# A change to a kernel

A Trainium2 kernel in raw Bass for eight cores. Each change is traced through the code before it is run; then its result is given, and at the end why.

## The inputs

From the reference program:

~~~python
kernel_name = 'mk_seq_preln_d1_jaxref_1024_e7882f'
def setup_inputs(seed: int = 0):
    np.random.seed(seed)
    _w = jnp.asarray
    def _L0_attn_setup():
        import jax, jax.numpy as jnp
        import numpy as np
        import math
        EMBED_DIM = 1024
        NUM_HEADS = 16
        NUM_KV_HEADS = 16
        DEPTH = 12
        HEAD_DIM = EMBED_DIM // NUM_HEADS // 2
        LAMBDA_INIT = 0.8 - 0.6 * math.exp(-0.3 * DEPTH)
        EPS = 1e-05
        THETA = 0.0001
        def rope(q):
            b, s, h, d = q.shape
            pos = jnp.arange(s, dtype=jnp.float32)[:, None]
            freq = 1.0 / THETA ** (2.0 * jnp.arange(d // 2, dtype=jnp.float32) / d)
            ang = pos * freq
            cos = jnp.cos(ang)[None, :, None, :].astype(q.dtype)
            sin = jnp.sin(ang)[None, :, None, :].astype(q.dtype)
            qr = q.reshape(b, s, h, d // 2, 2)
            q0, q1 = (qr[..., 0], qr[..., 1])
            out = jnp.stack([q0 * cos - q1 * sin, q0 * sin + q1 * cos], axis=-1)
            return out.reshape(q.shape)
        key = jax.random.key(seed)
        ks = jax.random.split(key, 10)
        d = EMBED_DIM
        sd = 1.0 / math.sqrt(d)
        return {'x': jax.random.normal(ks[0], (1, 2048, d), dtype=jnp.float32), 'Wq': jax.random.normal(ks[1], (d, d), dtype=jnp.float32) * sd, 'Wk': jax.random.normal(ks[2], (d, d), dtype=jnp.float32) * sd, 'Wv': jax.random.normal(ks[3], (d, d), dtype=jnp.float32) * sd, 'Wo': jax.random.normal(ks[4], (d, d), dtype=jnp.float32) * sd, 'lambda_q1': jax.random.normal(ks[5], (HEAD_DIM,), dtype=jnp.float32) * 0.1, 'lambda_k1': jax.random.normal(ks[6], (HEAD_DIM,), dtype=jnp.float32) * 0.1, 'lambda_q2': jax.random.normal(ks[7], (HEAD_DIM,), dtype=jnp.float32) * 0.1, 'lambda_k2': jax.random.normal(ks[8], (HEAD_DIM,), dtype=jnp.float32) * 0.1, 'subln_g': jnp.ones((2 * HEAD_DIM,), dtype=jnp.float32)}
    _L0_attn_in = _L0_attn_setup()
    def _L0_ffn_setup():
        import jax, jax.numpy as jnp
        import numpy as np
        B, S, D, E = (4, 4096, 1024, 8)
        key = jax.random.key(seed)
        ks = jax.random.split(key, 6)
        scale = 1.0 / np.sqrt(D)
        return {'tokens': jax.random.normal(ks[0], (B, S, D), dtype=jnp.float32), 'gate_w': jax.random.normal(ks[1], (D, E), dtype=jnp.float32) * scale, 'w0': jax.random.normal(ks[2], (D, D), dtype=jnp.float32) * scale, 'b0': jax.random.normal(ks[3], (D,), dtype=jnp.float32) * 0.01, 'w1': jax.random.normal(ks[4], (D, D), dtype=jnp.float32) * scale, 'b1': jax.random.normal(ks[5], (D,), dtype=jnp.float32) * 0.01}
    _L0_ffn_in = _L0_ffn_setup()
    _d = {
        "L0_attn_x": _L0_attn_in["x"],
        "L0_attn_Wq": _L0_attn_in["Wq"],
        "L0_attn_Wk": _L0_attn_in["Wk"],
        "L0_attn_Wv": _L0_attn_in["Wv"],
        "L0_attn_Wo": _L0_attn_in["Wo"],
        "L0_attn_lambda_q1": _L0_attn_in["lambda_q1"],
        "L0_attn_lambda_k1": _L0_attn_in["lambda_k1"],
        "L0_attn_lambda_q2": _L0_attn_in["lambda_q2"],
        "L0_attn_lambda_k2": _L0_attn_in["lambda_k2"],
        "L0_attn_subln_g": _L0_attn_in["subln_g"],
        "L0_ffn_gate_w": _L0_ffn_in["gate_w"],
        "L0_ffn_w0": _L0_ffn_in["w0"],
        "L0_ffn_b0": _L0_ffn_in["b0"],
        "L0_ffn_w1": _L0_ffn_in["w1"],
        "L0_ffn_b1": _L0_ffn_in["b1"],
    }
    _x0 = _d["L0_attn_x"]
    _d["L0_attn_x"] = jax.random.normal(jax.random.fold_in(jax.random.key(seed), 1), (4, 4096, 1024), dtype=_x0.dtype)
    del _x0
    return _d
~~~

## The kernel

This version passes the check below. Parts that the changes do not touch are left out, as marked.

~~~python
import numpy as np
import ml_dtypes
import concourse.bass as bass
import concourse.mybir as mybir
from concourse.bass_utils import run_bass_kernel_spmd
from contextlib import ExitStack
F32 = mybir.dt.float32
BF16 = mybir.dt.bfloat16
I32 = mybir.dt.int32
AF = mybir.ActivationFunctionType
ALU = mybir.AluOpType
AX = mybir.AxisListType
B, S, D = 4, 4096, 1024
QT = 2048
NT = 32
NCH = 8
LAMBDA_INIT = 0.8 - 0.6 * float(np.exp(-3.6))
EPS = 1e-5
SCALE = float(1.0 / np.sqrt(32.0))
NU = 32
US = 2 * NT
NTL = NU * US
RING = 12
GROUP = 4
XB = 8
# ... lines 26 to 32 stand in the diff
        self.n = 0
    def up(self, by=1):
        self.n += by
        return self.n
def unit_order():
    order = [(p, qc) for p in range(4) for qc in range(3)]
    order += [(p, qc) for qc in range(2) for p in (4, 5)]
    order += [(p, qc) for qc in range(2) for p in (6, 7)]
# ... lines 41 to 80 left out
def burst_of(u, ls):
    slot, r = ls // 8, ls % 8
    places = (3, 4, 7) if slot == 3 and norm_of(u) else BURSTS
    return (slot, places.index(r)) if u < NU and r in places else (None, None)
def tail_slot(u, k):
    for c in range(3):
        if 0 <= 8 * u + k - TAIL_AT[c] < 34:
            return c, 8 * u + k - TAIL_AT[c]
    return None, None
# ... lines 90 to 102 left out
def part_of(u, ls):
    slot, b = burst_of(u, ls)
# ... lines 105 to 116 left out
def value_order():
    values, sums, k, g = [], [], 0, 0
    for i in range(NTL + US):
        u, ls = i // US, i % US
# ... lines 121 to 145 left out
def use_numbers():
    use, rot = {}, {}
    def add(label):
# ... lines 149 to 169 left out
        for ls in range(US):
# ... lines 171 to 179 left out
USE, ROT, FIRST_MAIN, FIRST_END = use_numbers()
VALUES, SUMS = value_order()
def stored_all(kind, q, b):
    return 32 * sum(1 for k, r in ROT.items() if k[:2] == (kind, q) and r % 2 == b)
def square_set(q, ev):
    if q == 0:
        return ((0, None), (0, ("n", 0, 0)), (1, None))[ev]
    return ((0, ("n", 0, 1) if q == 1 else ("n", q - 1, 2)),
            (1, ("n", 0, 2) if q == 1 else ("n", q - 1, 1)),
            (0, ("n", q, 0)))[ev]
def build_program():
    nc = bass.Bass("TRN2", target_bir_lowering=False)
    def din(name, shape, dt=F32):
        return nc.dram_tensor(name, shape, dt, kind="ExternalInput").ap()
    def dint(name, shape, dt=BF16):
        return nc.dram_tensor(name, shape, dt, kind="Internal").ap()
# ... lines 196 to 205 left out
    gvec_d = din("gvec", [128, 1])
    lamv_d = din("lamv", [1, 128])
# ... lines 208 to 210 left out
    identf_d = din("identf", [128, 128])
    ones32_d = din("ones32", [128, 32], BF16)
    blk8_d = din("blk8", [128, 32], BF16)
    out_d = nc.dram_tensor("out", [QT, D], F32, kind="ExternalOutput").ap()
    K_s = dint("K_s", [4, 2, 128, S])
    Q_s = dint("Q_s", [4, 2, 128, QT])
    V_s = dint("V_s", [8, 128, NT * 128])
# ... lines 218 to 220 left out
    def sem(name):
        return st.enter_context(nc.semaphore(name))
# ... lines 223 to 226 left out
    s_cst = sem("s_cst")
# ... lines 228 to 230 left out
    s_wk = sem("s_wk")
    s_wq = sem("s_wq")
    s_wv = sem("s_wv")
# ... lines 234 to 238 left out
    s_h = sem("s_h")
    s_tr = sem("s_tr")
    s_ht = sem("s_ht")
    s_pu = sem("s_pu")
    s_pe = sem("s_pe")
    s_re = sem("s_re")
    s_rt = sem("s_rt")
    s_sqt = sem("s_sqt")
    s_sqv = sem("s_sqv")
    s_kst = [[sem(f"s_kst{q}_{b}") for b in range(2)] for q in range(4)]
    s_qst = [[sem(f"s_qst{q}_{b}") for b in range(2)] for q in range(4)]
    s_vst = [[sem(f"s_vst{q}_{b}") for b in range(2)] for q in range(4)]
    s_mp = sem("s_mp")
    s_ml = sem("s_ml")
    s_ms = sem("s_ms")
    s_mr = sem("s_mr")
    s_mst = sem("s_mst")
    s_kz = sem("s_kz")
# ... lines 257 to 262 stand in the diff
    s_zb = sem("s_zb")
    s_xy = sem("s_xy")
    s_zf = sem("s_zf")
    s_cu = sem("s_cu")
    s_cl = sem("s_cl")
    s_cr = sem("s_cr")
    s_can = sem("s_can")
# ... lines 270 to 289 left out
    identb = sb(st, "identb_s", [128, 128], BF16)
    identf = sb(st, "identf_s", [128, 128], F32)
    ones32 = sb(st, "ones32_s", [128, 32], BF16)
    blk8 = sb(st, "blk8_s", [128, 32], BF16)
    ones8 = sb(st, "ones8", [8, 512], BF16)
    gvec = sb(st, "gvec_s", [128, 1], F32)
    gg = sb(st, "gg_s", [128, 1], F32)
    lamv = sb(st, "lamv_s", [128, 128], F32)
# ... lines 298 to 300 left out
    mx = sb(st, "mx", [32, 16], F32)
# ... lines 302 to 304 left out
    rst = sb(st, "rst", [128, 16], F32)
    rsp = sb(st, "rsp", [128, 32], F32)
    Kb = [sb(st, f"Kb{i}", [128, S], BF16) for i in range(3)]
# ... lines 308 to 310 left out
    Vb = [sb(st, f"Vb{i}", [128, NT * 128], BF16) for i in range(2)]
    Qb = [[sb(st, f"Qb{i}_{m}", [128, 512], BF16) for m in range(2)] for i in range(3)]
    xs = sb(st, "xs", [128, 512], F32)
    asum = sb(st, "asum", [128, 512], F32)
    zt = sb(st, "zt", [128, 512], F32)
# ... lines 316 to 318 left out
    zm = sb(st, "zm", [128, 16], F32)
    zl = sb(st, "zl", [128, 16], F32)
    zi = sb(st, "zi", [128, 16], F32)
    zrep = zt
    hbs = ExitStack()
    hb = [sb(hbs, f"hb{i}", [128, D], BF16) for i in range(2)]
# ... lines 325 to 342 left out
    tec = sb(p1, "tec", [128, 512], F32)
    tes = sb(p1, "tes", [128, 512], F32)
    tos = sb(p1, "tos", [128, 512], F32)
    toc = sb(p1, "toc", [128, 512], F32)
    Est = [sb(p1, f"Est{i}", [128, 512], BF16) for i in range(2)]
    Ost = [sb(p1, f"Ost{i}", [128, 512], BF16) for i in range(2)]
    sqe = sb(p1, "sqe", [128, 512], BF16)
    sqo = sb(p1, "sqo", [128, 512], BF16)
    sqA = [sb(p1, f"sqA{i}", [128, 512], BF16) for i in range(4)]
    sqB = [sb(p1, f"sqB{i}", [128, 512], BF16) for i in range(4)]
# ... lines 353 to 377 left out
    trb = [ps(pro, f"trb{i}", [128, 1024], BF16) for i in range(2)]
# ... lines 379 to 398 left out
    def taken_before(label):
# ... lines 400 to 405 left out
        return USE[LAST_OUT[2 + n] if n < 6 else LAST[n - 6]] + 1
# ... lines 407 to 410 left out
    def sync_program(sp):
        def load_tile(t):
            if t >= XB:
                sp.wait_ge(s_h, t - XB + 1)
            sp.dma_start(out=xb[t % XB][:, :], in_=x_d[t * 128:(t + 1) * 128, :]
                         ).then_inc(s_xld[t % XB], 16)
        load_tile(0)
# ... lines 418 to 429 stand in the diff
                    sp.dma_start(out=dst[:, i * 1024:(i + 1) * 1024],
                                 in_=src[:, i * 1024:(i + 1) * 1024]).then_inc(s_tab[i], 16)
        def load_keys(u, m):
# ... lines 433 to 440 stand in the diff
            if ks >= 3:
                sp.wait_ge(s_smm, key_end(ks - 3))
            for hd in range(2):
                m8 = 4 * (p % 2) + 2 * hd + m
                for e in range(2):
                    r = 64 * hd + 16 * e
                    sp.dma_start(out=Kb[b][r:r + 16, :], in_=K_s[q, e, m8 * 16:m8 * 16 + 16, :]
                                 ).then_inc(s_kld[b], 16)
        def load_values(u):
            vs, p = value_seq(u), unit(u)[0]
            for i in range(2):
                sp.wait_ge(s_vst[p // 2][i], 128)
            if vs >= 2:
                sp.wait_ge(s_satt, value_end(vs - 2))
            sp.dma_start(out=Vb[vs % 2][:, :], in_=V_s[p, :, :]).then_inc(s_vld[vs % 2], 16)
        def load_queries(u):
            p, qc = unit(u)
            q, b = p // 2, u % 3
            for i in range(2):
                if stored_all("q", q, i) > 0:
                    sp.wait_ge(s_qst[q][i], stored_all("q", q, i))
            if u >= 3:
                sp.wait_ge(s_smm, US * (u - 2))
            for m in range(2):
                for hd in range(2):
                    m8 = 4 * (p % 2) + 2 * hd + m
                    for e in range(2):
                        r = 64 * hd + 16 * e
                        sp.dma_start(out=Qb[b][m][r:r + 16, :],
                                     in_=Q_s[q, e, m8 * 16:m8 * 16 + 16, qc * 512:qc * 512 + 512]
                                     ).then_inc(s_qld[b], 16)
        def load_shifts(u):
            p = unit(u)[0]
            q, b = p // 2, u % 3
            sp.wait_ge(s_mst, 16 * (q + 1))
            for m in range(2):
                for hd in range(2):
                    m8 = 4 * (p % 2) + 2 * hd + m
                    sp.dma_start(out=Qb[b][m][64 * hd + 32:64 * hd + 33, :],
                                 in_=M_s[q, m8:m8 + 1, :]).then_inc(s_qld[b], 16)
        def load_chunk(c):
            n = NCH if c < 3 else NCH - 1
            for b in range(2):
                sp.wait_ge(s_ast[c][b], chunk_stored(c, b, NU - 1 if c < 3 else NU - 2))
            if c == 0:
                sp.wait_ge(s_w2, 16)
            else:
                sp.wait_ge(s_pu, USE[("wo", c - 1, 3, 1)] + 1)
            sp.dma_start(out=attT.rearrange("p (g t) -> p g t", g=NCH)[:, 0:n, :],
                         in_=attn_v[:, 0:n, c * 512:(c + 1) * 512]).then_inc(s_atl, 16)
            for t in range(4):
                if c >= 1:
# ... lines 493 to 499 stand in the diff
            load_queries(u)
            if new:
                load_values(u)
            load_shifts(u)
            if new:
                load_keys(u, 1)
            if u in CHUNK_AT:
                load_chunk(CHUNK_AT[u])
        load_chunk(3)
        for t in range(4):
            for h in range(2):
                sp.wait_ge(s_y, 28 + 2 * t + h + 1)
                sp.dma_start(out=out_d[3 * 512 + t * 128:3 * 512 + t * 128 + 128, h * 512:h * 512 + 512],
                             in_=zb[t][:, h * 512:h * 512 + 512]).then_inc(s_fin[t], 16)
        for t in range(4):
            sp.wait_ge(s_out[t], 48)
            sp.wait_ge(s_fin[t], 32)
    def tensor_program(te):
        te.wait_ge(s_idb, 16)
        def open_use(label):
            if taken_before(label) > 0:
                te.wait_ge(s_pe, taken_before(label))
            return bank_of(label)
        def project(label, lo, hi):
            kind, q = label[0], label[1]
# ... lines 525 to 527 left out
            if kind == "v":
                for n in range(2 * lo, 2 * hi):
                    tl, cc = n // NCH, n % NCH
                    tok = cc * S + (2 * label[2] + tl) * 128
                    mm = te.matmul(bank.rearrange("p (r t c) -> p r t c", r=2, t=2)[:, :, tl, :],
# ... lines 533 to 535 left out
            else:
                c, e = label[2], label[3]
                w = wk if kind == "k" else wq
                for cc in range(lo, hi):
                    mm = te.matmul(bank[:, :], w[:, cc * 256 + e * 128:cc * 256 + e * 128 + 128],
                                   hT[:, cc * S + c * 512:cc * S + c * 512 + 512],
                                   start=(cc == 0), stop=(cc == NCH - 1), skip_group_check=True)
            if hi == NCH:
                mm.then_inc(s_pu, 1)
        def norms(q, ev):
            bank = open_use(("n", q, ev))
            sq = (sqA, sqB)[square_set(q, ev)[0]]
            c0 = 4 if ev == 1 else 0
            te.wait_ge(s_sqv, ROT[("q", q, 3) if ev == 2 else ("k", q, c0 + 3)] + 1)
            for j in range(4):
                mm = te.matmul(bank[32 * j:32 * j + 32, :], blk8[:, :], sq[j][:, :],
# ... lines 552 to 566 stand in the diff
            if part == 0:
# ... lines 568 to 573 stand in the diff
            elif part >= 2:
                project(("v", 0, 2 * c + part - 2), 0, NCH)
            if c == 4 and part == 1:
                te.wait_ge(s_cst, 80)
                norms(0, 0)
                norms(0, 2)
        norms(0, 1)
        te.wait_ge(s_pe, FIRST_MAIN)
        def score_tile(i):
            u, m, j = i // US, i // NT % 2, i % NT
# ... lines 584 to 591 stand in the diff
                r = 64 * hd
                for kh in range(2):
                    k0 = j * 128 + kh * 64
                    mm = te.matmul(psS[kh * 64:kh * 64 + 64, p * 1024 + hd * 512:p * 1024 + hd * 512 + 512],
                                   Kb[ks % 3][r:r + 64, k0:k0 + 64], Qb[u % 3][m][r:r + 64, :],
                                   start=True, stop=True, tile_position=(r, kh * 64))
            mm.then_inc(s_smm, 1)
        def value_tile(k):
# ... lines 600 to 608 stand in the diff
                for hd in range(2):
                    mm = te.matmul(bank[hd * 64:hd * 64 + 64, :],
                                   Vb[vs % 2][r:r + 64, j * 128 + hd * 64:j * 128 + hd * 64 + 64],
                                   pt[r:r + 64, p0 + hd * 512:p0 + hd * 512 + 512],
                                   start=(j == 0), stop=(j == NT - 1), tile_position=(r, hd * 64),
                                   skip_group_check=True)
            mm.then_inc(s_satt, 1)
        def sum_tiles(g):
            k = GROUP * g
            n, j = k // NT, k % NT
# ... lines 619 to 621 left out
            for q in range(GROUP):
                p0 = (k + q) % RING * 1024
                for hd in range(2):
                    c0 = 64 * (q % 2) + 32 * hd
                    mm = te.matmul(psZ[c0:c0 + 32, :], ones32[:, :],
# ... lines 627 to 629 left out
            mm.then_inc(s_zb, 1)
        def out_proj(label, lo, hi):
# ... lines 632 to 636 left out
            for cc in range(lo, hi):
                mm = te.matmul(bank[:, :], attT[:, cc * 512 + t * 128:cc * 512 + t * 128 + 128],
# ... lines 639 to 642 left out
        def turn_h2(label, lo, hi):
# ... lines 644 to 647 left out
            for j in range(lo // 2, hi // 2):
                f = (4 * a + j) * 128
                mm = te.transpose(bank[:, j * 128:j * 128 + 128], h2[t % 2][:, f:f + 128], identf[:, :])
            if hi == NCH:
                mm.then_inc(s_pu, 1)
        def gate(label, lo, hi):
# ... lines 654 to 659 left out
            for cc in range(lo, hi):
                mm = te.matmul(bank[:, 0:8], h2f[t % 2][:, cc * 128:cc * 128 + 128],
# ... lines 662 to 665 left out
        def expert(label, lo, hi):
# ... lines 667 to 670 left out
            for cc in range(lo, hi):
                mm = te.matmul(bank[:, :], h2T[t][:, cc * 128:cc * 128 + 128],
# ... lines 673 to 676 left out
        def side(label, lo, hi):
            kind = label[0]
# ... lines 679 to 688 left out
        for i in range(NTL + US):
            u, ls = i // US, i % US
# ... lines 691 to 701 left out
        def last_proj(t, h, lo, hi):
            bank = bank_of(("wo", 3, t, h))
            for cc in range(lo, hi):
                mm = te.matmul(bank[:, :], attT[:, cc * 512 + t * 128:cc * 512 + t * 128 + 128],
# ... lines 706 to 708 left out
        def turn_last(t):
            te.wait_ge(s_h2, 12 + t + 1)
            for a, bank in ((0, psX), (1, psY)):
# ... lines 712 to 715 left out
                for j in range(4):
                    f = (4 * a + j) * 128
                    mm = te.transpose(bank[:, j * 128:j * 128 + 128], h2[t % 2][:, f:f + 128],
# ... lines 719 to 741 left out
    def vector_program(ve):
        dv = Count()
        def step(inst):
            inst.then_inc(s_dv, 1)
            ve.wait_ge(s_dv, dv.up())
        def inverse_root(y, x, a):
            step(ve.tensor_scalar(y.bitcast(I32), x.bitcast(I32), -0.5, ROOT_BITS, op0=ALU.mult,
                                  op1=ALU.add))
            for _ in range(3):
                step(ve.scalar_tensor_tensor(a, y, -0.5, y, op0=ALU.mult, op1=ALU.mult))
                step(ve.tensor_tensor(a, a, x, op=ALU.mult))
                step(ve.scalar_tensor_tensor(y, a, 1.5, y, op0=ALU.add, op1=ALU.mult))
# ... lines 754 to 780 left out
        def rotate(label):
            kind, q, c, e = label
# ... lines 783 to 793 left out
            else:
                ve.tensor_tensor(tos[:, :], bank[:, :], sn, op=ALU.mult)
                ve.tensor_tensor(toc[:, :], bank[:, :], cs, op=ALU.mult).then_inc(s_pe, 1)
        def keep_values(label):
            _, q, vt = label
            ve.wait_ge(s_pu, USE[label] + 1)
            if vt >= 2:
                ve.wait_ge(s_vst[q][vt % 2], 16 * (vt // 2))
            elif q >= 1:
                ve.wait_ge(s_vst[q - 1][vt % 2], 128)
            ve.tensor_copy(vst[vt % 2][:, :], bank_of(label)[:, :]).then_inc(s_pe, 1)
        def largest(q, ev):
            label = ("n", q, ev)
            ve.wait_ge(s_pu, USE[label] + 1)
            ve.reduce_max(red[:, :], bank_of(label)[:, :], axis=AX.X).then_inc(s_pe, 1)
            ve.wait_ge(s_pe, USE[label] + 1)
            for j in range(4):
                i = ve.tensor_copy(mx[:, 4 * ev + j:4 * ev + j + 1], red[32 * j:32 * j + 32, :])
            step(i)
        def shift_product():
            ve.reduce_max(mx[:, 12:13], mx[:, 0:8], axis=AX.X)
            step(ve.reduce_max(mx[:, 13:14], mx[:, 8:12], axis=AX.X))
            ve.tensor_tensor(mx[:, 14:15], mx[:, 12:13], mx[:, 13:14], op=ALU.mult).then_inc(s_mp, 1)
        def shift_row(q):
            ve.wait_ge(s_ms, q + 1)
            if q >= 1:
# ... lines 820 to 836 stand in the diff
                continue
# ... lines 838 to 853 stand in the diff
                ve.wait_ge(s_can, n // 2)
            ve.wait_ge(s_zb, (n + 1) * NT // GROUP)
            ve.transpose(zt[:, :], psZ[:, :]).then_inc(s_zf, 1)
            ve.wait_ge(s_zf, n + 1)
        def take_values(n):
            ve.wait_ge(s_satt, (n + 1) * NT)
            step(ve.tensor_copy(xs[:, :], psX[:, :]))
            ve.tensor_tensor(asum[:, :], xs[:, :], psY[:, :], op=ALU.add).then_inc(s_xy, 1)
        def invert():
            zt3 = zt.rearrange("p (b r) -> p b r", r=32)
            step(ve.tensor_tensor(zr[0:64, :], zt3[0:64, :, 0], zt3[64:128, :, 0], op=ALU.add))
            step(ve.reciprocal(zr[0:64, :], zr[0:64, :]))
# ... lines 866 to 872 left out
        def first_map(u):
            ve.wait_ge(s_xy, 2 * u + 1)
            step(ve.tensor_tensor(t1[u % 2][:, :], asum[:, :], zrep[:, :], op=ALU.mult))
        def second_map(u):
            ve.wait_ge(s_xy, 2 * u + 2)
            step(ve.tensor_tensor(xs[:, :], asum[:, :], zrep[:, :], op=ALU.mult))
            step(ve.scalar_tensor_tensor(t1[u % 2][:, :], xs[:, :], lamneg[:, 0:1], t1[u % 2][:, :],
                                         op0=ALU.mult, op1=ALU.add))
        def turn_squares(u):
            step(ve.tensor_tensor(xs[:, :], t1[u % 2][:, :], t1[u % 2][:, :], op=ALU.mult))
            step(ve.transpose(zt[:, :], xs[:, :]))
        def mean_square(u):
            step(ve.reduce_sum(zp[:, :], zt.rearrange("p (b r) -> p b r", r=32)[:, :, :], axis=AX.X))
            for g in range(4):
                h0 = 64 * (g // 2)
# ... lines 888 to 900 stand in the diff
                ve.wait_ge(s_ast[qc][u % 2], chunk_stored(qc, u % 2, u - 2))
            dst = anbuf[u % 2][:, :]
            if u == NU - 1:
                ve.wait_ge(s_pu, USE[("wo", 2, 3, 1)] + 1)
                dst = attT[:, (NCH - 1) * 512:NCH * 512]
            ve.scalar_tensor_tensor(dst, t1[u % 2][:, :], gg[:, 0:1], zrep[:, :],
                                    op0=ALU.mult, op1=ALU.mult).then_inc(s_can, 1)
        def add_residual(label):
            _, c, t, h = label
            ve.wait_ge(s_pu, USE[label] + 1)
            ve.wait_ge(s_x1l[t], 16 * (c + 1))
            ve.tensor_tensor(x1[t][:, h * 512:h * 512 + 512], bank_of(label)[:, :],
                             x1[t][:, h * 512:h * 512 + 512], op=ALU.add).then_inc(s_pe, 1)
        def keep_turned(label):
            _, c, t, a = label
            ve.wait_ge(s_pu, USE[label] + 1)
            if 4 * c + t >= 2:
                ve.wait_ge(s_h2t, 2 * (4 * c + t - 2) + a + 1)
            ve.tensor_copy(h2f[t % 2][:, a * 512:a * 512 + 512], bank_of(label)[:, :]
                           ).then_inc(s_pe, 1)
        def keep_logits(label):
            _, c, t = label
            ve.wait_ge(s_pu, USE[label] + 1)
            ve.tensor_copy(lg[:, 8 * t:8 * t + 8], bank_of(label)[:, 0:8]).then_inc(s_pe, 1)
        def keep_expert(label):
# ... lines 926 to 931 left out
            ve.tensor_tensor(zb[t][:, h * 512:h * 512 + 512], bank_of(label)[:, :],
                             bbc[e][:, h * 512:h * 512 + 512], op=ALU.add).then_inc(s_pe, 1)
        def take(label):
            kind = label[0]
# ... lines 936 to 941 left out
            elif kind == "t":
                keep_turned(label)
            elif kind == "g":
                keep_logits(label)
            else:
                keep_expert(label)
        def stats2(c, t):
            ve.wait_ge(s_pe, USE[("wo", c, t, 1)] + 1)
            ve.bn_stats(bst[:, 0:6], x1[t][:, 0:512])
            step(ve.bn_stats(bst[:, 6:12], x1[t][:, 512:1024]))
            step(ve.bn_aggr(mv[:, 2 * t:2 * t + 2], bst[:, 0:12]))
# ... lines 953 to 959 stand in the diff
                ve.wait_ge(s_pu, USE[("t", ct[0], ct[1], 1)] + 1)
            ve.tensor_scalar(h2[t % 2][:, :], x1[t][:, :], mv[:, 2 * t:2 * t + 1], rst[:, 4 + t:5 + t],
                             op0=ALU.subtract, op1=ALU.mult).then_inc(s_h2, 1)
        def first_choice(c):
            lg3 = lg.rearrange("p (t e) -> p t e", e=8)
            ve.wait_ge(s_pe, USE[("g", c, 3)] + 1)
            step(ve.reduce_max(gs[:, 0:4], lg3, axis=AX.X))
            m1 = gs[:, 0:4].unsqueeze(2).to_broadcast([128, 4, 8])
            ve.tensor_tensor(lgd.rearrange("p (t e) -> p t e", e=8)[:, :, :], lg3, m1,
                             op=ALU.subtract).then_inc(s_g1, 1)
            ve.tensor_tensor(gs[:, 4:8], lg3[:, :, 0], gs[:, 0:4], op=ALU.is_equal)
            step(ve.tensor_tensor(lgm.rearrange("p (t e) -> p t e", e=8)[:, :, :], lg3, m1,
# ... lines 972 to 992 left out
        def add_expert(c, e, t):
            dst = (x1[t], zb[t])[e]
# ... lines 995 to 1016 left out
        for i in range(NTL + US):
            u, ls = i // US, i % US
            if ls == 1 and u >= 1:
                take_sums(2 * u - 1)
            if ls == 33 and u < NU:
                take_sums(2 * u)
            if ls == 3 and u >= 1:
                take_values(2 * u - 1)
            if ls == 35 and u < NU:
                take_values(2 * u)
            label, lo, hi = part_of(u, ls)
# ... lines 1028 to 1033 stand in the diff
                invert()
                spread(zq)
            if ls == 8 and u >= 1:
                second_map(u - 1)
# ... lines 1038 to 1044 stand in the diff
            if u < NU and ls == NORM_STEP and norm_of(u):
                largest(norm_of(u)[0], norm_of(u)[1])
                if norm_of(u)[1] == 2:
                    shift_product()
            if ls == 28 and u >= 1:
                finish_unit(u - 1)
            if ls == 31 and u < NU and norm_of(u) and norm_of(u)[1] == 2:
                shift_row(norm_of(u)[0])
        def stats_last(t):
            ve.wait_ge(s_pe, USE[("wo", 3, t, 1)] + 1)
            ve.bn_stats(bst[:, 0:6], x1[t][:, 0:512])
            step(ve.bn_stats(bst[:, 6:12], x1[t][:, 512:1024]))
# ... lines 1057 to 1059 left out
        def add_half(t, h):
# ... lines 1061 to 1064 left out
            ve.scalar_tensor_tensor(zb[t][:, f], zb[t][:, f], gs[:, 36 + t:37 + t], x1[t][:, f],
                                    op0=ALU.mult, op1=ALU.add).then_inc(s_y, 1)
# ... lines 1067 to 1089 left out
    def scalar_program(sc):
        def lambda_exps():
            sc.wait_ge(s_lam, 1)
            sc.activation(lamr[:, 2:3], lamr[:, 0:1], AF.Exp)
            sc.activation(lamr[:, 3:4], lamr[:, 1:2], AF.Exp).then_inc(s_lam, 1)
        def rstd(t):
            a = t % XB
            sc.wait_ge(s_var, t + 1)
            sc.activation(rsp[:, 24 + a:25 + a], rsp[:, a:a + 1], AF.Ln).then_inc(s_lnl, 1)
# ... lines 1099 to 1101 left out
        def normalize(t):
            a, b = t % XB, t % 2
            sc.wait_ge(s_nmr, t + 1)
            if t >= 2:
                sc.wait_ge(s_tr, t - 1)
            sc.activation(hb[b][:, :], xb[a][:, :], AF.Identity, bias=rsp[:, 16 + a:17 + a],
                          scale=rsp[:, 8 + a:9 + a]).then_inc(s_h, 1)
        def keep_turned(t):
            sc.wait_ge(s_tr, t + 1)
            sc.copy(hT_v[:, :, t * 128:(t + 1) * 128],
                    trb[t % 2].rearrange("p (c f) -> p c f", c=NCH)[:, :, :]).then_inc(s_ht, 1)
# ... lines 1113 to 1124 stand in the diff
            sc.wait_ge(s_mp, q + 1)
# ... lines 1126 to 1137 stand in the diff
            sc.wait_ge(s_g2, c + 1)
            sc.activation(gs[:, 40:44], gs[:, 16:20], AF.Exp).then_inc(s_ge, 1)
        def tanh_half(c, e, t):
            sc.wait_ge(s_pe, USE[("e", c, e, t, 1)] + 1)
            if c == 3:
                sc.wait_ge(s_h2t, 32)
            elif e == 0 and t < 2:
                sc.wait_ge(s_pu, USE[("t", c, t + 2, 1)] + 1)
            else:
                sc.wait_ge(s_y, 8 * c + 4 * e + t - 1)
            sc.activation(tanh_of(c, e, t)[:, :], zb[t][:, :], AF.Tanh, scale=0.5).then_inc(s_sil, 1)
# ... lines 1149 to 1156 left out
        sc.wait_ge(s_pe, FIRST_MAIN)
        for i in range(NTL + US):
            u, ls = i // US, i % US
            p, r = i % 2, i % RING
            if i < NTL:
                sc.wait_ge(s_smm, i + 1)
                if i >= RING and (i - RING) % GROUP == 0:
                    sc.wait_ge(s_zb, (i - RING) // GROUP + 1)
# ... lines 1165 to 1170 stand in the diff
            if b == 1 and tail_slot(u, slot)[0] is not None:
                between(*tail_slot(u, slot))
        def normalize_last(t):
            sc.wait_ge(s_v2, t + 1)
            sc.activation(rst[:, 8 + t:9 + t], rst[:, t:t + 1], AF.Ln).then_inc(s_l2, 1)
            sc.activation(mv[:, 8 + t:9 + t], mv[:, 2 * t:2 * t + 1], AF.Identity, scale=-1.0
                          ).then_inc(s_nm, 1)
            sc.wait_ge(s_l2, t + 1)
            sc.activation(rst[:, 4 + t:5 + t], rst[:, 8 + t:9 + t], AF.Exp, scale=-0.5
# ... lines 1180 to 1182 left out
            sc.activation(rst[:, 12 + t:13 + t], mv[:, 8 + t:9 + t], AF.Identity,
                          scale=rst[:, 4 + t:5 + t]).then_inc(s_nm, 1)
# ... lines 1185 to 1189 left out
            sc.activation(h2[t % 2][:, :], x1[t][:, :], AF.Identity, bias=rst[:, 12 + t:13 + t],
                          scale=rst[:, 4 + t:5 + t]).then_inc(s_h2, 1)
# ... lines 1192 to 1212 left out
    def gpsimd_program(gp):
        def load_weight(kind, q):
            dst, src, done = {"k": (wk, wk_d, s_wk), "q": (wq, wq_d, s_wq), "v": (wv, wv_d, s_wv)}[kind]
            if q >= 1:
                last = {"k": ("k", q - 1, 7, 1), "q": ("q", q - 1, 3, 1), "v": ("v", q - 1, 15)}
                gp.wait_ge(s_pu, USE[last[kind]] + 1)
            gp.dma_start(out=dst.rearrange("p (c f) -> p c f", c=NCH)[:, :, :],
                         in_=src.rearrange("(c p) f -> p c f", p=128)[:, :, q * 256:q * 256 + 256]
                         ).then_inc(done, 16)
        for kind in "kqv":
            load_weight(kind, 0)
        for b in range(3):
            gp.memset(Kb[b][:, :], 1.0)
            for m in range(2):
                i = gp.memset(Qb[b][m][:, :], 0.0)
        i.then_inc(s_kz, 1)
        stored = [None, None]
        def rotate(kind, q, c):
# ... lines 1231 to 1241 stand in the diff
            for e, src in ((0, Est[b]), (1, Ost[b])):
                gp.dma_start(out=dram[q, e, :, c * 512:c * 512 + 512], in_=src[:, :]
# ... lines 1244 to 1249 stand in the diff
            sq = (sqA, sqB)[square_set(q, ev)[0]][c % 4]
            gp.tensor_tensor(sqe[:, :], Est[b][:, :], Est[b][:, :], op=ALU.mult)
            gp.tensor_tensor(sqo[:, :], Ost[b][:, :], Ost[b][:, :], op=ALU.mult).then_inc(s_sqt, 1)
            gp.wait_ge(s_sqt, r + 1)
            gp.tensor_tensor(sq[:, :], sqe[:, :], sqo[:, :], op=ALU.add).then_inc(s_sqv, 1)
            gp.wait_ge(s_sqv, r + 1)
        def store_values(q, vt):
            b = vt % 2
            gp.wait_ge(s_pe, USE[("v", q, vt)] + 1)
            gp.dma_start(out=V_s.rearrange("r p f -> p r f")[:, 2 * q:2 * q + 2, vt * 256:vt * 256 + 256],
                         in_=vst[b].rearrange("p (r f) -> p r f", r=2)[:, :, :]
                         ).then_inc(s_vst[q][b], 16)
        def store_row(q):
# ... lines 1263 to 1275 stand in the diff
            gp.wait_ge(s_can, u + 1)
            gp.dma_start(out=attn_s[p * 128:(p + 1) * 128, qc * 512:qc * 512 + 512],
                         in_=anbuf[u % 2][:, :]).then_inc(s_ast[qc][u % 2], 16)
        def load_last_weights():
            gp.wait_ge(s_pe, USE[("v", 3, 15)] + 1)
            for i in range(2):
                gp.wait_ge(s_vst[3][i], 128)
                gp.wait_ge(s_kst[3][i], 128)
                gp.wait_ge(s_qst[3][i], 64)
            gp.wait_ge(s_mst, 64)
            for dst, src in ((wo, wo_d), (wT[0], w0_d), (wT[1], w1_d)):
                gp.dma_start(out=dst.rearrange("p (c f) -> p c f", c=NCH)[:, :, :],
                             in_=src.rearrange("(c p) f -> p c f", p=128)).then_inc(s_w2, 16)
            for dst, src in ((bbc[0], b0_d), (bbc[1], b1_d)):
                gp.dma_start(out=dst[:, :], in_=src[0:1, :].partition_broadcast(128)).then_inc(s_w2, 16)
            gp.dma_start(out=gwf.rearrange("p (c e) -> p c e", c=NCH)[:, :, :],
                         in_=gw_d.rearrange("(c p) e -> p c e", p=128)).then_inc(s_w2, 16)
        def cast_turned(c, t, a):
            if c < 3:
                gp.wait_ge(s_pe, USE[("t", c, t, a)] + 1)
            else:
                gp.wait_ge(s_te, 2 * t + a + 1)
            if c >= 1 and a == 0:
                gp.wait_ge(s_pu, USE[("e", c - 1, 1, t, 1)] + 1)
# ... lines 1300 to 1358 left out
def kernel(L0_attn_x, L0_attn_Wq, L0_attn_Wk, L0_attn_Wv, L0_attn_Wo,
# ... lines 1360 to 1364 left out
    lamv = np.concatenate([f32(L0_attn_lambda_q1), f32(L0_attn_lambda_k1),
# ... lines 1366 to 1368 left out
    shared = {
# ... lines 1370 to 1373 left out
        "gvec": np.tile(f32(L0_attn_subln_g), 2).reshape(128, 1), "lamv": lamv,
        "identb": ident.astype(ml_dtypes.bfloat16), "identf": ident,
        "ones32": np.ones((128, 32), dtype=np.float32).astype(ml_dtypes.bfloat16),
        "blk8": np.tile(np.kron(np.eye(8, dtype=np.float32), np.ones((16, 1), dtype=np.float32)),
# ... lines 1378 to 1398 left out
~~~

## The check

Each version is built for the chip and then run in the instruction-level simulator with its race detector on. The run must end, and the outputs must be finite and agree with the reference within bounds. A version can fail by a data race, a semaphore race, a deadlock, NaN or inf, wrong values, a read of memory that it has not written, or a refusal by the build. The simulator fills memory that was never written with NaN and refuses most reads of bytes that still belong to an earlier tile.

## Change 1, to the kernel above

~~~diff
--- before.py
+++ after.py
@@ -26,7 +26,10 @@
 BURSTS = (2, 4, 7)
 CUTS = (0, 3, 6, NCH)
 NORM_STEP = 25
-ROOT_STEP = 20
+EARLY = (4, 8)
+ROOT_STEPS = (22, 25)
+ROOT_STEP = 24
+NEWTON_FROM = 15
 ROOT_BITS = float(0x5F3759DF)
 class Count:
     def __init__(self):
@@ -257,6 +260,7 @@
     s_kld = [sem(f"s_kld{i}") for i in range(3)]
     s_qld = [sem(f"s_qld{i}") for i in range(3)]
     s_vld = [sem(f"s_vld{i}") for i in range(2)]
+    s_q0 = sem("s_q0")
     s_smm = sem("s_smm")
     s_se = sem("s_se")
     s_satt = sem("s_satt")
@@ -418,12 +422,16 @@
         sp.dma_start(out=identb[:, :], in_=identb_d[:, :]).then_inc(s_idb, 16)
         for t in range(1, 4):
             load_tile(t)
-        for dst, src in ((identf, identf_d), (ones32, ones32_d),
-                         (blk8, blk8_d), (gvec, gvec_d)):
-            sp.dma_start(out=dst[:, :], in_=src[:, :]).then_inc(s_cst, 16)
-        sp.dma_start(out=lamv[:, :], in_=lamv_d[0:1, :].partition_broadcast(128)).then_inc(s_cst, 16)
         for t in range(4, NT):
+            if t in (4, 5, 7):
+                sp.wait_ge({4: s_wk, 5: s_wq, 7: s_wv}[t], 16)
             load_tile(t)
+            if t == 9:
+                for dst, src in ((identf, identf_d), (ones32, ones32_d),
+                                 (blk8, blk8_d), (gvec, gvec_d)):
+                    sp.dma_start(out=dst[:, :], in_=src[:, :]).then_inc(s_cst, 16)
+                sp.dma_start(out=lamv[:, :], in_=lamv_d[0:1, :].partition_broadcast(128)
+                             ).then_inc(s_cst, 16)
             if t % 4 == 0 and t < 20:
                 i = t // 4 - 1
                 for dst, src in ((cosT, cos_d), (sinT, sin_d)):
@@ -433,8 +441,6 @@
             ks = key_seq(u, m)
             p = unit(u)[0]
             q, b = p // 2, ks % 3
-            if ks == 0:
-                sp.wait_ge(s_kz, 1)
             for i in range(2):
                 if stored_all("k", q, i) > 0:
                     sp.wait_ge(s_kst[q][i], stored_all("k", q, i))
@@ -493,7 +499,24 @@
                     sp.wait_ge(s_y, 8 * (c - 1) + 4 + t + 1)
                 r = c * 512 + t * 128
                 sp.dma_start(out=x1[t][:, :], in_=x_d[r:r + 128, :]).then_inc(s_x1l[t], 16)
-        for u in range(NU):
+        def load_first():
+            load_queries(0)
+            sp.wait_ge(s_kz, 1)
+            early = 7 * 512
+            for f, n in ((slice(0, early), 1), (slice(early, S), 0)):
+                for i in range(2):
+                    sp.wait_ge(s_kst[0][i], stored_all("k", 0, i) - 32 * n * (i == ROT[("k", 0, 7)] % 2))
+                for hd in range(2):
+                    for e in range(2):
+                        r = 64 * hd + 16 * e
+                        sp.dma_start(out=Kb[0][r:r + 16, f],
+                                     in_=K_s[0, e, 32 * hd:32 * hd + 16, f]).then_inc(s_kld[0], 16)
+                for i in range(2):
+                    sp.wait_ge(s_vst[0][i], 128 - 16 * n)
+                sp.dma_start(out=Vb[0][:, f], in_=V_s[0, :, f]).then_inc(s_vld[0], 16)
+            load_keys(0, 1)
+        load_first()
+        for u in range(1, NU):
             new = FRESH[u]
             if new:
                 load_keys(u, 0)
@@ -552,15 +575,17 @@
                                start=True, stop=True, tile_position=(0, 32 * j),
                                skip_group_check=True)
             mm.then_inc(s_pu, 1)
+        def turn_tile(t):
+            te.wait_ge(s_h, t + 1)
+            if t >= 2:
+                te.wait_ge(s_ht, t - 1)
+            for c in range(NCH):
+                mm = te.transpose(trb[t % 2][:, c * 128:(c + 1) * 128],
+                                  hb[t % 2][:, c * 128:(c + 1) * 128], identb[:, :])
+            mm.then_inc(s_tr, 1)
         for t in range(NT + 4):
-            if t < NT:
-                te.wait_ge(s_h, t + 1)
-                if t >= 2:
-                    te.wait_ge(s_ht, t - 1)
-                for c in range(NCH):
-                    mm = te.transpose(trb[t % 2][:, c * 128:(c + 1) * 128],
-                                      hb[t % 2][:, c * 128:(c + 1) * 128], identb[:, :])
-                mm.then_inc(s_tr, 1)
+            if t < NT and t not in EARLY:
+                turn_tile(t)
             c, part = t // 4 - 1, t % 4
             if c < 0:
                 continue
@@ -568,6 +593,8 @@
                 te.wait_ge(s_ht, 4 * c + 4)
                 project(("k", 0, c, 0), 0, NCH)
                 project(("k", 0, c, 1), 0, NCH)
+                if t in EARLY:
+                    turn_tile(t)
             elif part == 1 and c < 4:
                 project(("q", 0, c, 0), 0, NCH)
                 project(("q", 0, c, 1), 0, NCH)
@@ -584,8 +611,12 @@
             p = i % 2
             ks = key_seq(u, m)
             if j == 0:
-                te.wait_ge(s_kld[ks % 3], 64 * (ks // 3 + 1))
-                te.wait_ge(s_qld[u % 3], 192 * (u // 3 + 1))
+                te.wait_ge(s_kld[ks % 3], 64 * (ks // 3 + 1 + (ks % 3 == 0 and i > 0)))
+                te.wait_ge(s_qld[u % 3], 192 * (u // 3 + 1) - 64 * (u % 3 == 0))
+                if i == 0:
+                    te.wait_ge(s_q0, 1)
+            if i == 28:
+                te.wait_ge(s_kld[0], 128)
             if i >= 2:
                 te.wait_ge(s_se, i - 1)
             for hd in range(2):
@@ -600,9 +631,11 @@
             n, j = k // NT, k % NT
             vs, p0 = value_seq(n // 2), k % RING * 1024
             if j == 0:
-                te.wait_ge(s_vld[vs % 2], 16 * (vs // 2 + 1))
+                te.wait_ge(s_vld[vs % 2], 16 * (vs // 2 + 1 + (vs % 2 == 0 and k > 0)))
                 if n >= 1:
                     te.wait_ge(s_xy, n)
+            if k == 28:
+                te.wait_ge(s_vld[0], 32)
             te.wait_ge(s_se, k + 1)
             for kh, bank in ((0, psX), (1, psY)):
                 r = 64 * kh
@@ -820,17 +853,45 @@
                 ve.wait_ge(s_mst, 16 * q)
             ve.tensor_scalar(mrow[:, :], ones8[:, :], mx[0:8, 15:16], -1.0, op0=ALU.mult,
                              op1=ALU.mult).then_inc(s_mr, 1)
+        def last_keys():
+            r = ROT[("k", 0, 7)]
+            b = r % 2
+            sq = (sqA, sqB)[square_set(0, 1)[0]][3]
+            ve.wait_ge(s_kst[0][b], stored_all("k", 0, b) - 32)
+            ve.wait_ge(s_sqv, r)
+            ve.wait_ge(s_pe, USE[("k", 0, 7, 1)] + 1)
+            ve.tensor_tensor(Est[b][:, :], tec[:, :], tos[:, :], op=ALU.subtract).then_inc(s_re, 1)
+            ve.tensor_tensor(Ost[b][:, :], tes[:, :], toc[:, :], op=ALU.add).then_inc(s_rt, 1)
+            ve.wait_ge(s_re, r + 1)
+            ve.tensor_tensor(sqe[:, :], Est[b][:, :], Est[b][:, :], op=ALU.mult)
+            ve.wait_ge(s_rt, r + 1)
+            ve.tensor_tensor(sqo[:, :], Ost[b][:, :], Ost[b][:, :], op=ALU.mult).then_inc(s_sqt, 1)
+            ve.wait_ge(s_sqt, r + 1)
+            ve.tensor_tensor(sq[:, :], sqe[:, :], sqo[:, :], op=ALU.add).then_inc(s_sqv, 1)
+        def first_shifts():
+            ve.wait_ge(s_ms, 1)
+            ve.wait_ge(s_kz, 1)
+            step(ve.transpose(zt[0:32, 0:32], mx[:, 15:16].to_broadcast([32, 32])))
+            for m in range(2):
+                for hd in range(2):
+                    m8 = 2 * hd + m
+                    i = ve.tensor_scalar(Qb[0][m][64 * hd + 32:64 * hd + 33, :], ones8[0:1, :],
+                                         zt[0:1, m8:m8 + 1], -1.0, op0=ALU.mult, op1=ALU.mult)
+            i.then_inc(s_q0, 1)
         for t in range(3):
             stats(t)
         shift(0)
-        for t in range(NT + 5):
+        def ahead(t):
             if t + 1 < NT:
                 shift(t + 1)
             if t + 3 < NT:
                 stats(t + 3)
-            if t == 3:
+        for t in range(NT + 5):
+            if not 5 <= t <= 8:
+                ahead(t)
+            if t == 12:
                 lambda_products()
-            if t == 6:
+            if t == 15:
                 lambda_weight()
             c, part = (t - 1) // 4 - 1, (t - 1) % 4
             if c < 0:
@@ -838,16 +899,21 @@
             if part == 0:
                 rotate(("k", 0, c, 0))
                 rotate(("k", 0, c, 1))
+                if c == 7:
+                    last_keys()
             elif part == 1 and c < 4:
                 rotate(("q", 0, c, 0))
                 rotate(("q", 0, c, 1))
             elif part >= 2:
                 keep_values(("v", 0, 2 * c + part - 2))
+            if 5 <= t <= 8:
+                ahead(t)
             if c == 4 and part == 1:
                 largest(0, 0)
                 largest(0, 2)
         largest(0, 1)
         shift_product()
+        first_shifts()
         shift_row(0)
         def take_sums(n):
             if n % 2 == 0 and n >= 2:
@@ -888,13 +954,13 @@
                 step(ve.tensor_tensor(zm[32 * g:32 * g + 32, :], zp[h0:h0 + 32, :],
                                       zp[h0 + 32:h0 + 64, :], op=ALU.add))
             i = ve.tensor_scalar(zm[:, :], zm[:, :], 1.0 / 64, float(EPS), op0=ALU.mult, op1=ALU.add)
-            if u < NU - 1:
+            if NEWTON_FROM <= u < NU - 1:
                 step(i)
             else:
                 i.then_inc(s_cu, 1)
         def finish_unit(u):
-            if u == NU - 1:
-                ve.wait_ge(s_cr, 1)
+            if not NEWTON_FROM <= u < NU - 1:
+                ve.wait_ge(s_cr, min(u, NEWTON_FROM) + 1)
             spread(zi)
             if u >= 2:
                 p, qc = unit(u - 2)
@@ -953,7 +1019,6 @@
             if t == 3:
                 step(ve.tensor_scalar(rst[:, 0:4], mv[:, 0:8].rearrange("p (t k) -> p t k", k=2)[:, :, 1],
                                       float(EPS), None, op0=ALU.add))
-                inverse_root(rst[:, 4:8], rst[:, 0:4], rst[:, 8:12])
         def normalize2(c, t):
             if 4 * c + t >= 2:
                 ct = (c, t - 2) if t >= 2 else (c - 1, t + 2)
@@ -1028,6 +1093,8 @@
             if label and hi == NCH:
                 take(label)
             slot, b = burst_of(u, ls)
+            if b == 1 and tail_slot(u, slot)[1] == 8:
+                inverse_root(rst[:, 4:8], rst[:, 0:4], rst[:, 8:12])
             if b == 2 and tail_slot(u, slot)[0] is not None:
                 after(*tail_slot(u, slot))
             if (ls == 8 and u >= 1) or (ls == 40 and u < NU):
@@ -1038,7 +1105,7 @@
             if ls == 16 and u >= 1:
                 turn_squares(u - 1)
                 mean_square(u - 1)
-            if ls == ROOT_STEP and 1 <= u < NU:
+            if ls == ROOT_STEP and NEWTON_FROM < u < NU:
                 inverse_root(zi[:, :], zm[:, :], zl[:, :])
             if ls == 40 and u < NU:
                 first_map(u)
@@ -1113,12 +1180,14 @@
         rstd(0)
         rstd(1)
         for t in range(NT):
+            if t in EARLY:
+                keep_turned(t - 1)
             normalize(t)
-            if t >= 1:
+            if t >= 1 and t not in EARLY:
                 keep_turned(t - 1)
             if t + 2 < NT:
                 rstd(t + 2)
-            if t == 5:
+            if t == 14:
                 lambda_exps()
         keep_turned(NT - 1)
         def shift_root(q):
@@ -1126,12 +1195,16 @@
             sc.activation(mx[:, 14:15], mx[:, 14:15], AF.Ln).then_inc(s_ml, 1)
             sc.wait_ge(s_ml, q + 1)
             sc.activation(mx[:, 15:16], mx[:, 14:15], AF.Exp, scale=0.5).then_inc(s_ms, 1)
+        def root_log(u):
+            sc.wait_ge(s_cu, u + 1)
+            sc.activation(zl[:, :], zm[:, :], AF.Ln).then_inc(s_cl, 1)
+        def inverse_root(u):
+            sc.wait_ge(s_cl, u + 1)
+            sc.activation(zi[:, :], zl[:, :], AF.Exp, scale=-0.5).then_inc(s_cr, 1)
         def last_root():
             sc.activation(lamr[0:8, 6:7], ones8[:, 0:1], AF.Ln)
-            sc.wait_ge(s_cu, 1)
-            sc.activation(zl[:, :], zm[:, :], AF.Ln).then_inc(s_cl, 1)
-            sc.wait_ge(s_cl, 1)
-            sc.activation(zi[:, :], zl[:, :], AF.Exp, scale=-0.5).then_inc(s_cr, 1)
+            root_log(NEWTON_FROM)
+            inverse_root(NEWTON_FROM)
         def gate_exp(c):
             sc.wait_ge(s_g1, c + 1)
             sc.activation(lgd[:, :], lgd[:, :], AF.Exp).then_inc(s_ge, 1)
@@ -1165,6 +1238,10 @@
                     sc.wait_ge(s_satt, i - RING + GROUP)
                 sc.activation(pt[:, r * 1024:r * 1024 + 1024], psS[:, p * 1024:p * 1024 + 1024],
                               AF.Exp, scale=SCALE).then_inc(s_se, 1)
+            if ls == ROOT_STEPS[0] and 1 <= u <= NEWTON_FROM:
+                root_log(u - 1)
+            if ls == ROOT_STEPS[1] and 1 <= u <= NEWTON_FROM:
+                inverse_root(u - 1)
             if ls == 29 and u < NU and norm_of(u) and norm_of(u)[1] == 2:
                 shift_root(norm_of(u)[0])
             slot, b = burst_of(u, ls)
@@ -1231,11 +1308,13 @@
             r = ROT[(kind, q, c)]
             b = r % 2
             done = (s_kst if kind == "k" else s_qst)[q][b]
-            gp.wait_ge(s_pe, USE[(kind, q, c, 1)] + 1)
-            if stored[b] is not None:
-                gp.wait_ge(stored[b][0], stored[b][1])
-            gp.tensor_tensor(Est[b][:, :], tec[:, :], tos[:, :], op=ALU.subtract).then_inc(s_re, 1)
-            gp.tensor_tensor(Ost[b][:, :], tes[:, :], toc[:, :], op=ALU.add).then_inc(s_rt, 1)
+            here = (kind, q, c) != ("k", 0, 7)
+            if here:
+                gp.wait_ge(s_pe, USE[(kind, q, c, 1)] + 1)
+                if stored[b] is not None:
+                    gp.wait_ge(stored[b][0], stored[b][1])
+                gp.tensor_tensor(Est[b][:, :], tec[:, :], tos[:, :], op=ALU.subtract).then_inc(s_re, 1)
+                gp.tensor_tensor(Ost[b][:, :], tes[:, :], toc[:, :], op=ALU.add).then_inc(s_rt, 1)
             gp.wait_ge(s_re, r + 1)
             gp.wait_ge(s_rt, r + 1)
             dram = K_s if kind == "k" else Q_s
@@ -1244,6 +1323,9 @@
                              ).then_inc(done, 16)
             n = stored[b][1] if stored[b] is not None and stored[b][0] is done else 0
             stored[b] = (done, n + 32)
+            if not here:
+                gp.wait_ge(s_sqv, r + 1)
+                return
             ev = 2 if kind == "q" else c // 4
             if c % 4 == 0 and square_set(q, ev)[1]:
                 gp.wait_ge(s_pu, USE[square_set(q, ev)[1]] + 1)
@@ -1263,13 +1345,15 @@
             gp.wait_ge(s_mr, q + 1)
             gp.dma_start(out=M_s[q, :, :], in_=mrow[:, :]).then_inc(s_mst, 16)
         for c in range(NCH):
+            if c == 7:
+                load_weight("k", 1)
             rotate("k", 0, c)
             if c < 4:
                 rotate("q", 0, c)
             store_values(0, 2 * c)
             store_values(0, 2 * c + 1)
         store_row(0)
-        for kind in "kqv":
+        for kind in "qv":
             load_weight(kind, 1)
         def store_unit(u):
             p, qc = unit(u)
~~~

### Trace

**Step 1. Hunks in order.**
- Constants: EARLY, ROOT_STEPS, ROOT_STEP 24, NEWTON_FROM 15. New semaphore `s_q0`.
- SP: constant loads move to t == 9. Tile loads 4, 5 and 7 wait on the weights. `load_keys` loses its `s_kz` wait. `load_first` fills `Kb[0]` and `Vb[0]` in two pieces each. The unit loop starts at 1.
- PE: `turn_tile` for t = 4 and 8 follows the key projection. Waits on `s_kld`, `s_qld`, `s_vld` and `s_q0` change, with extra waits at tile 28.
- DVE: `last_keys` and `first_shifts` are new, `ahead` moves for t = 5..8, the lambda steps move, and the root work is split at NEWTON_FROM. The root for `rst` moves to tail slot 8.
- ACT: `keep_turned` is reordered for EARLY tiles, `lambda_exps` moves to t = 14, and `root_log`/`inverse_root` are new.
- GpSimd: key chunk 7 skips its arithmetic, and `load_weight("k", 1)` moves to c == 7.

**Step 2. Does the EARLY order deadlock?**
At t = 4 PE waits `s_ht` ≥ 4 and then projects. ACT does `keep_turned(3)` before `normalize(4)`, so `s_ht` reaches 4. `turn_tile(4)` then needs `s_h` 5, which needs shift(4) from DVE at t = 3.
At t = 6 `normalize(6)` needs shift(6) from `ahead(5)`, behind `rotate(("k", 0, 0, 0))`, which PE feeds at t = 4. Its `s_tr` ≥ 5 comes from `turn_tile(4)`.
At t = 8 `keep_turned(7)` needs `turn_tile(7)`, whose `normalize(7)` needs shift(7) from `ahead(6)`, behind the q rotation of PE t = 5. shift(8) sits behind `keep_values` of PE t = 6. Each need points backward, so no cycle forms.

**Step 3. Lambda steps.**
ACT at t = 14 waits on DVE's t = 12 products, which sit behind values that PE projects at t = 10. DVE at t = 15 waits for ACT t = 14, which needs shift(14), stats(16) (both at DVE t = 13) and `turn_tile(13)`. The constants are issued at SP t = 9, after `s_h` ≥ 2. All of these are earlier. The DVE lambda helper bodies are left out.

**Step 4. `last_keys`.**
ROT runs k0=0, q0=1, ..., q3=7, k4=8, ..., k7=11, so r = 11 and b = 1. Buffer 1 previously held k5 (r = 9); stored_all is 64, so the wait is `s_kst[0][1]` ≥ 32: k5's two stores. `s_sqv` ≥ 11 puts GpSimd's reads of `sqe`/`sqo` for k6 before DVE's writes. It also follows the GpSimd wait on ("n", 0, 0) at chunk 4, which protects `sqA[3]`.
DVE raises `s_re`, `s_rt`, `s_sqt` and `s_sqv` to 12; GpSimd takes no turn at r = 11 and waits `gp.wait_ge(s_sqv, r + 1)` before r = 12. Each result is waited on before its reader. Both inputs start at partition 0, so the Vector hang clause does not arise.

**Step 5. `first_shifts`.**
Is row 32 of `Qb[0]` written before the memset? `ve.wait_ge(s_kz, 1)` closes that. The transpose puts mx[m8, 15] at zt[0, m8]; m8 = 2·hd + m matches `load_shifts` for p = 0. Outputs start at partitions 32 and 96, apart from the query rows 0..31 and 64..95. PE waits `s_q0`. Operands are SBUF throughout.

**Step 6. `load_queries(0)` now precedes the `s_kz` wait.**
Could the query DMA meet the memset? It waits on `s_qst[0]`. Those stores are issued after `gp.wait_ge(s_re, r + 1)`, raised by GpSimd arithmetic behind the memsets. Each Q7 core works in order and completion needs all eight, so the memsets are finished. Counts: unit 0 gives 128 on `s_qld[0]`; unit 3 gives 128 + 192 = 320 = 192·2 − 64. Agreed.

**Step 7. Roots and the weight load.**
`s_cu` rises for units 0..14 and 31: 16 increments, and `root_log(15)` waits for 16. `finish_unit(31)` waits min(31, 15) + 1 = 16. Units 15..30 use DVE's root at loop u = 16..31. The handover of `zl`/`zi` follows `s_cr` 15. `load_weight("k", 1)` waits for the last q = 0 key projection, so `wk` is free. For `rst`, the tail functions between stats and normalization are left out, so the placement at slot 8 cannot be settled from print.

**Step 8. The split loads of `Kb[0]`: source side.**
Piece one covers columns 0..3583, key chunks 0..6, waiting `s_kst[0][0]` ≥ 192 and `s_kst[0][1]` ≥ 32. Values wait 112 on both parities, so vt 0..13, columns 0..3583. Piece two waits for the full counts. DRAM sources are written in time.

**Step 9. The split loads: destination counts.**
Piece one issues four DMAs, each `.then_inc(s_kld[0], 16)`: 64. Piece two issues four more on the same semaphore: 128. PE at i = 0 waits `64 * (0 + 1 + 0)` = 64 and reads columns 0..127; at i = 28 it waits 128.
Does anything make piece one land before piece two is issued? Between them SP waits only on `s_vst` and `s_kst`, which count stores to DRAM. No line waits on `s_kld[0]` there. PE's first tile is held by `s_q0` and FIRST_MAIN, neither of which counts a load into `Kb[0]`. Piece two can be issued once chunk 7 is stored, around the same time.
So the 64 can be made of part of piece one and part of piece two. The Trainium skill's page "DMA: Bandwidth & Descriptors" says HWDGE completion is not FIFO per issuing engine, and that two DMAs in flight sharing one semaphore can pass a wait before the first has landed. Program order on SP does not close this.

**Step 10. The same question on `s_vld[0]`.**
`value_tile(0)` waits 16; both pieces of `Vb[0]` add 16 each with no `s_vld` wait between them. Sixteen may be a mixture. At k = 28 the wait of 32 covers all.
The later waits (128 for a reuse of ks 0, 192 for ks 3, 32 for vs 0 again) are whole totals and cause no ambiguity.

**Step 11. Contrary evidence.**
The old `sp.wait_ge(s_w2, 16)` also stands at a partial total of several DMAs, so the check may accept same-queue counts in issue order. That wait guards no particular one of those destinations in the printed lines, whereas here the data behind the count is read. In normal timing piece one lands well before piece two, so values would be right.

**Step 12. Weighing.**
Deadlock, legality and other counts close where printed. The open fault is the partial wait of 64 on `s_kld[0]`, met first by PE, followed by 16 on `s_vld[0]`; both are possible rather than certain mixtures. A semaphore race is forecast, with a substantial chance that the detector takes one SP queue as ordered and the version passes.

Verdict before the run: it fails with a semaphore race (chance of passing: 46 in 100).

### Result

The version failed with a semaphore race.

~~~text
SemaphoreRace: SP (I-140) increments semaphore 161:s_kld0 from 64 to 80 and is not ordered after PE (I-1991)'s wait for it >= 64, which can be met by SP (I-131) (incremented it to 16), SP (I-132) (incremented it to 32), SP (I-133) (incremented it to 48), SP (I-134) (incremented it to 64) and also by SP (I-132) (incremented it to 32), SP (I-133) (incremented it to 48), SP (I-134) (incremented it to 64) and this update: on hardware the wait may pass after either.
~~~

## Trying a fix

Steps 9 and 10 found this. I-131 to I-134 are piece one's four key loads, I-140 is piece two's first, and I-1991 is PE's wait for 64 at i = 0. SP must see 64 on `s_kld[0]` and 16 on `s_vld[0]` before issuing piece two.

~~~diff
--- before.py
+++ after.py
@@ -507,4 +507,7 @@
                 for i in range(2):
                     sp.wait_ge(s_kst[0][i], stored_all("k", 0, i) - 32 * n * (i == ROT[("k", 0, 7)] % 2))
+                if n == 0:
+                    sp.wait_ge(s_kld[0], 64)
+                    sp.wait_ge(s_vld[0], 16)
                 for hd in range(2):
                     for e in range(2):
~~~

Every increment of piece two now comes after all the increments that PE's first waits count, so 64 and 16 can only mean piece one. The totals 128 and 32 stay. SP waits only for DMAs it has already issued, so no cycle forms. The remaining risk is a fault that this message hid, such as the early query load against the memset or the left-out tail steps around `rst`. A pass is likelier than not. Chance of passing: 82 in 100.

The patched version passed the check.

The pass confirms that SP's waits for 64 and 16 before piece two close the race under this check; the patched version was not run on a chip. They cure the fault. SP now issues piece two, and every load after it, only once piece one has landed in both buffers. The value wait was not tested alone. "SP must see 64" is too strong: a semaphore of its own for one piece would also separate the counts.

## Why change 1 failed

The rule is on the Trainium skill's page "DMA: Bandwidth & Descriptors": HWDGE completion is not FIFO per issuing engine, and of two DMAs in flight that share one semaphore, the later can fill the count before the earlier has landed. Before the change all four DMAs of a key load together made the 64, and the next load into that buffer waited on `s_smm`.

On a chip. PE could read `Kb[0]` rows not yet loaded, which still hold the memset's 1.0 (not run).

The trace in hindsight. Step 9 decided it: four DMAs make 64, four more make 128, and no line between them waits on `s_kld[0]`. The recounted numbers that bear on the change hold: r = 11, 192 and 32 for `s_kst`, 112 for `s_vst`, 320 for `s_qld[0]`, 16 for `s_cu`.

Step 11's "piece one lands well before piece two" is a guess that no printed line gives. Its doubt that the check may take same-queue counts in issue order is settled by the message for this SP pair. Step 7 left `rst` open on left-out lines, and the pass of the patched version closes it only as far as that check reaches.

Step 10's second place, 16 on `s_vld[0]`, is not named by the message. The patched version orders it too, with SP's wait for 16.

To carry over. When DMAs that share a semaphore are awaited at a partial count, such as the pieces of one split load, check whether increments of a later DMA can make up the earlier one's count. They cannot if they are ordered after the wait, or after the increments that the wait counts. Issue order on one SP queue gives neither.
